# A change to a kernel

A Trainium2 kernel in raw Bass. Each change is traced through the code before it is run; then its result is given, and at the end why.

## The inputs

The reference program's inputs, by name, type and shape:

~~~text
x: float32 [32, 128, 144]
cond_1152: float32 [32, 144]
L0_cond_W_qkv: float32 [144, 432]
L0_cond_b_qkv: float32 [432]
L0_cond_W_proj: float32 [144, 144]
L0_cond_b_proj: float32 [144]
L0_cond_W_fc1: float32 [144, 576]
L0_cond_b_fc1: float32 [576]
L0_cond_W_fc2: float32 [576, 144]
L0_cond_b_fc2: float32 [144]
L0_cond_W_ada: float32 [144, 864]
L0_cond_b_ada: float32 [864]
L1_cond_w_adaln: float32 [144, 864]
L1_cond_b_adaln: float32 [864]
L1_cond_w_qkv: float32 [144, 432]
L1_cond_b_qkv: float32 [432]
L1_cond_w_proj: float32 [144, 144]
L1_cond_b_proj: float32 [144]
L1_cond_w_gate: float32 [144, 4]
L1_cond_w1: float32 [4, 144, 576]
L1_cond_b1: float32 [4, 576]
L1_cond_w2: float32 [4, 576, 144]
L1_cond_b2: float32 [4, 144]
L2_cond_ln1_w: float32 [144]
L2_cond_ln1_b: float32 [144]
L2_cond_wq: float32 [144, 144]
L2_cond_wk: float32 [144, 144]
L2_cond_wv: float32 [144, 144]
L2_cond_wo: float32 [144, 144]
L2_cond_wo_b: float32 [144]
L2_cond_ln2_w: float32 [144]
L2_cond_ln2_b: float32 [144]
L2_cond_fc1_w: float32 [144, 576]
L2_cond_fc1_b: float32 [576]
L2_cond_fc2_w: float32 [576, 144]
L2_cond_fc2_b: float32 [144]
L2_cond_ada_w: float32 [144, 864]
L2_cond_ada_b: float32 [864]
L3_cond_P: float32 [144, 64]
L3_cond_W: float32 [2016, 144]
L3_cond_b: float32 [2016]
~~~

## The kernel

This version passes the check below. Parts that the changes do not touch are left out, as marked.

~~~python
import numpy as np
import concourse.bass as bass
from concourse import mybir
from contextlib import ExitStack
F32 = mybir.dt.float32
F32R = mybir.dt.float32r
ALU = mybir.AluOpType
ACT = mybir.ActivationFunctionType
AX = mybir.AxisListType
NB, T, C = 32, 128, 144
NH, HD = 16, 9
LAYERS = 3
C0 = 128
C1 = C - C0 + 1
S3 = 3 * C1
XW = C0 + S3
G, HG, HP = 4, 4, 32
WQKV = 2 * G * 128 + C
WC = 3 * C
FF = 4 * C
NE = 4
# ... lines 22 to 24 left out
WM = (FF, NE * FF + NE, FF)
WMX = max(WM)
# ... lines 27 to 29 left out
MT = 4
NM = NB // MT
NP = NB // 2
NL = NP + MT // 2
# ... lines 34 to 38 left out
K_ID, K_MQ, K_MK, K_MH, K_MW, K_IOTA, K_EYE, K_SGN, K_LOW = 0, 128, 129, 130, 131, 132, 133, 197, 261
K_N = K_LOW + NE * NE
# ... lines 41 to 48 left out
def program(nc, d, out, gates_dram, skew_dram):
    ctx = ExitStack()
    with ctx:
# ... lines 52 to 56 left out
        K = sb("K", [128, K_N])
        ident = K[:, K_ID:K_ID + 128]
# ... lines 59 to 66 left out
        col1 = sb("col1", [S3, LAYERS, 4, NB])
# ... lines 68 to 70 left out
        Mhi, Mlo = sb("Mhi", [C0, WMX], F32R), sb("Mlo", [C0, WMX], F32R)
        MW3 = sb("MW3", [128, WMX], F32R)
# ... lines 73 to 78 left out
        hs = sb("hs", [S3, MT * 128])
        hshi = sb("hshi", [S3, MT * 128], F32R)
# ... lines 81 to 108 left out
        def raw(n):
            return BIG[:, RAW0:RAW0 + n], BIG[0:S3, RAW0 + n:RAW0 + 2 * n]
# ... lines 111 to 121 left out
        VG = 4
        VB = [sb(f"VB{n}", [128, VG * C]) for n in range(2)]
# ... lines 124 to 143 left out
        PS = [PSA[:, 0:512], PSA[:, 512:1024], PSB[:, 0:512], PSB[:, 512:1024]]
# ... lines 145 to 150 left out
        m_cast, m_split = sem("mlp_weights_cast"), sem("mlp_weights_split")
# ... lines 152 to 156 left out
        s_st0, s_var, s_ln = sem("first_stats"), sem("variance_ready"), sem("rstd_steps")
        xh_ready, xt_done = sem("xh_ready"), sem("xt_done")
# ... lines 159 to 191 left out
        def rstd_part(l, mlp, part):
            return 2 * (2 * l + mlp) + part
# ... lines 194 to 196 left out
        def n_batch(l, mlp):
            return (2 * l + mlp) * NB
        def n_gated(l, mlp):
            return (l + mlp + int(l == 2)) * NB
        def n_h(l, mlp):
            return l * (NP + NM + 1) + mlp * (NP + 1)
# ... lines 203 to 210 left out
        def qkv_bank(pn, s):
            return PS[3 if pn % NP == 0 and s else 4]
# ... lines 213 to 223 left out
        def _(sp):
            sp.dma_start(ctmp[:, 0, :], d["cond_t"][0:C0, :]).then_inc(ld_cond, 16)
            sp.dma_start(ctmp[0:C - C0, 1, :], d["cond_t"][C0:C, :]).then_inc(ld_cond, 16)
            sp.dma_start(K[:, :], d["consts"]).then_inc(ld_cond, 16)
# ... lines 228 to 233 left out
            def load_raw(name, n, s):
                wr, wr3 = raw(n)
                sp.dma_start(wr, d[name][0:C0, :]).then_inc(s, 16)
                for k in range(3):
                    load_rows(sp, wr3[k * C1:(k + 1) * C1, :], d[name], s)
# ... lines 239 to 253 left out
            sp.dma_start(lnc[0:S3, 4:8], d["ln_col"][C0:XW, :]).then_inc(ld_ln, 16)
# ... lines 255 to 258 left out
            for l in range(LAYERS):
                sp.wait_ge(a_split, 2 * l + 2)
                sp.wait_ge(s_cps, LAYERS)
                load_raw(f"wm{l}", WM[l], ld_wm)
# ... lines 263 to 268 left out
                def sp_step(b, u):
                    wait(sp, res_done, n_batch(l, 0) + b - 3)
                    sp.dma_start(gate[:, u, :], gates_dram[cut(b, 1), 2 * l * C:(2 * l + 1) * C]
                                 .broadcast_to([128, C])).then_inc(gate_ld[u], 16)
                def load_mlp_gate(m, par):
                    wait(sp, res_done, n_batch(l, 1) + MT * (m - 1) if m > 1 else n_batch(l, 0))
# ... lines 275 to 285 left out
                sp.wait_ge(m_split, 8 * (l + 1))
# ... lines 287 to 316 left out
        def _(dve):
# ... lines 318 to 348 left out
            def columns(l, ps):
                dve.wait_ge(s_ct, 1 if l == 0 else LAYERS)
                V.tensor_copy(col0[:, l, :, :], ps[:, 0:128].rearrange("p (k n) -> p k n", k=4))
                V.tensor_copy(col1[:, l, :, :], ps[0:S3, 128:256].rearrange("p (k n) -> p k n", k=4)).then_inc(s_cev, 1)
            def columns_rest():
# ... lines 354 to 358 left out
                for ph in range(2):
                    for t, rows, c in ((col0, C0, 0), (col1, S3, 4)):
                        b_ = lnc[0:rows, c + 2 * ph + 1:c + 2 * ph + 2]
                        last = V.scalar_tensor_tensor(t[0:rows, L2, 2 * ph, :], t[0:rows, L2, 2 * ph + 1, :], b_,
                                                      t[0:rows, L2, 2 * ph, :], ALU.mult, ALU.add)
                last.then_inc(s_cln, 1)
                dve.wait_ge(s_cln, 1)
                for ph in range(2):
                    for t, rows, c in ((col0, C0, 0), (col1, S3, 4)):
                        last = V.tensor_scalar(t[0:rows, L2, 2 * ph + 1, :], t[0:rows, L2, 2 * ph + 1, :],
                                               lnc[0:rows, c + 2 * ph:c + 2 * ph + 1], None, ALU.mult)
                last.then_inc(s_cln, 1)
            def qkv_split(l):
                wr, wr3 = raw(WQKV)
                dve.wait_ge(a_cast, 2 * l + 2)
                (qk, v), (qk3, v3) = compact(wr, C0), compact(wr3, S3)
                hi, lo, w3 = (t[:, 0:2 * C].rearrange("p (h w) -> p h w", w=HD) for t in (Ahi, Alo, AW3))
                V.tensor_tensor(lo, qk, hi.bitcast(F32), ALU.subtract)
                V.tensor_tensor(Alo[:, 2 * C:WC], v, Ahi[:, 2 * C:WC].bitcast(F32), ALU.subtract).then_inc(a_split, 1)
                m = K[0:S3, K_MW:K_MW + 1]
# ... lines 379 to 392 stand in the diff
                if k == 0:
                    dve.wait_ge(s_st0, n) if l + mlp == 0 else dve.wait_ge(res_done, n_batch(l, mlp) - NB + n)
                    V.tensor_tensor(mean[:, at], st6[:, at, 1], st6[:, at, 4], ALU.add)
                    V.tensor_tensor(rtmp[:, 0, at], st6[:, at, 1], st6[:, at, 4], ALU.subtract)
                    V.tensor_tensor(var[:, at], st6[:, at, 2], st6[:, at, 5], ALU.add).then_inc(s_var, 1)
                elif k == 1:
                    dve.wait_ge(s_var, 3 * r + 1)
                    V.tensor_scalar(mean[:, at], mean[:, at], 0.5, None, ALU.mult)
                    V.tensor_scalar(var[:, at], var[:, at], 1.0 / C, EPS[l], ALU.mult, ALU.add)
                    V.tensor_tensor(rtmp[:, 0, at], rtmp[:, 0, at], rtmp[:, 0, at], ALU.mult).then_inc(s_var, 1)
                elif k == 2:
                    dve.wait_ge(s_var, 3 * r + 2)
                    V.scalar_tensor_tensor(var[:, at], rtmp[:, 0, at], 0.25, var[:, at], ALU.mult, ALU.add).then_inc(s_var, 1)
                elif k == 3:
                    dve.wait_ge(s_var, 3 * r + 3)
                    bits = var[:, at].bitcast(mybir.dt.int32)
                    V.tensor_scalar(rtmp[:, 1, at].bitcast(mybir.dt.int32), bits, -0.5, float(RSQRT_BITS), ALU.mult, ALU.add)
                    V.tensor_scalar(var[:, at], var[:, at], -0.5, None, ALU.mult).then_inc(s_ln, 1)
                else:
                    y, new = rtmp[:, 1, at], rstd[:, at] if k == 12 else rtmp[:, 1, at]
                    dve.wait_ge(s_ln, 10 * r + k - 3)
                    if k % 3 == 1:
                        V.tensor_tensor(rtmp[:, 2, at], y, y, ALU.mult).then_inc(s_ln, 1)
                    elif k % 3 == 2:
                        V.tensor_tensor(rtmp[:, 2, at], rtmp[:, 2, at], var[:, at], ALU.mult).then_inc(s_ln, 1)
                    else:
                        V.scalar_tensor_tensor(new, rtmp[:, 2, at], 1.5, y, ALU.add, ALU.mult).then_inc(s_ln, 1)
            def deviations(l, mlp, part):
                for k in range(13):
                    deviation(l, mlp, part, k)
                dve.wait_ge(s_ln, 10 * rstd_part(l, mlp, part) + 10)
            def normalise(b, slot):
                mu, rs = mean[:, cut(b, 1)], rstd[:, cut(b, 1)]
                V.tensor_scalar(xh[:, slot, 0:C0], xb(b, 0, C0), mu, rs, ALU.subtract, ALU.mult)
                tail = xh[:, slot, C0:XW].rearrange("p (k c) -> p k c", k=3)[:, :, 0:C1 - 1]
                src = xb(b, C0, C).rearrange("p (o c) -> p o c", o=1).broadcast_to([128, 3, C1 - 1])
                V.tensor_scalar(tail, src, mu, rs, ALU.subtract, ALU.mult).then_inc(xh_ready, 1)
            def low_parts(par, n0, n1):
                V.tensor_tensor(hlo[:, par, n0:n1], hf[:, n0:n1], hhi[:, par, n0:n1].bitcast(F32), ALU.subtract)
                V.scalar_tensor_tensor(h3[0:S3, par, n0:n1], hshi[:, n0:n1].bitcast(F32), K[0:S3, K_MH:K_MH + 1], hs[:, n0:n1],
# ... lines 433 to 441 left out
            def attention(l):
                def h_second(P):
                    dve.wait_ge(hhi_ready, n_h(l, 0) + P + 1)
                    n0 = 256 * (P == NP + 1)
                    low_parts(0 if P >= NP else P % 2, n0, n0 + 256)
                def qk_low(pn, s):
                    dve.wait_ge(v_ev, 2 * pn + s + 1)
                    ps = qkv_bank(pn, s)[:, 0:2 * C].rearrange("p (k h w) -> p k h w", k=2, h=NH)
                    for k, at in ((0, 2 * HD), (1, HD)):
                        last = V.tensor_tensor(qt[:, s, k, :, at:at + HD], ps[:, k], qt[:, s, k, :, 0:HD].bitcast(F32), ALU.subtract)
# ... lines 452 to 457 left out
                def max_row(b, u):
                    dve.wait_ge(mt_done, NB * l + b + 1)
                    q = Q[:, u // 2, :, (u % 2) * 128:(u % 2) * 128 + 128]
                    V.tensor_tensor(q, q.bitcast(F32), PS[5][:, 0:128].rearrange("p (o n) -> p o n", o=1).broadcast_to([128, G, 128]),
                                    ALU.add).then_inc(mrow, 1)
                def back_heads(b):
                    rows = tail_bank(b)[:, 0:256].rearrange("p (s w) -> p s w", w=HP)[:, :, 0:2 * (HD + 1)]
                    return rows.rearrange("p s (j w) -> p s j w", j=2)
                def inverse_sums(b, u):
                    dve.wait_ge(otr_done, NB * l + b + 1)
                    V.reciprocal(rsum[:, u % 2, :].rearrange("p (s j) -> p s j", j=2), back_heads(b)[:, :, :, HD]).then_inc(rs_done, 1)
                def normalise_out(b, u):
                    dve.wait_ge(rs_done, NB * l + b + 1)
                    V.tensor_tensor(oq[:, u % 2, 0:C].rearrange("p (s j w) -> p s j w", j=2, w=HD),
                                    back_heads(b)[:, :, :, 0:HD],
                                    rsum[:, u % 2, :].rearrange("p (s j o) -> p s j o", j=2, o=1).broadcast_to([128, 8, 2, HD]),
# ... lines 474 to 480 stand in the diff
                        if dev:
                            deviation(*dev, k)
                    e, o = 2 * i, 2 * i + 1
                    if at(0):
                        row_max(e, 0)
                    step(0)
                    if 0 <= i + 1 < NL:
                        h_second(i + 1)
                    if stats:
                        first_stats(stats)
                    if late:
                        late(0)
                    step(1)
# ... lines 494 to 499 stand in the diff
                        late(1)
                    step(3)
                    if 0 <= o - 4 < NB:
                        inverse_sums(o - 4, o % 2)
                        normalise_out(o - 4, o % 2)
                    step(4)
                    if at(-1):
                        qk_low(NP * l + i + 1, 0)
                    step(5)
                    if at(0):
                        max_row(e, e % 4)
                    if late:
                        late(2)
                    step(6)
                    if 0 <= i + 2 < NL:
                        normalise((e + 4) % NB, e % 4)
# ... lines 516 to 519 left out
                    if late:
                        late(3)
# ... lines 522 to 533 left out
                        normalise_out(e - 2, e % 2)
                    step(12)
                    if at(0):
                        max_row(o, o % 4)
                    if 0 <= o - 4 < NB:
                        update(o - 4)
                    if at(-1):
                        qk_low(NP * l + i + 1, 1)
                    if dev:
                        dve.wait_ge(s_ln, 10 * rstd_part(*dev) + 10)
                def gated_at(b, u):
                    dve.wait_ge(y_done, NB * l + b + 1)
                    dve.wait_ge(gate_ld[u], 16 * (NB // 4 * l + b // 4 + 1))
                    gated(tail_bank(b)[:, 0:C], gate[:, u, :], b)
                def passage(rows, low):
                    b = NB - 4
# ... lines 550 to 555 stand in the diff
                    update(b + 1)
                    inverse_sums(b + 2, 0)
                    normalise_out(b + 2, 0)
                    inverse_sums(b + 3, 1)
                    normalise_out(b + 3, 1)
                    gated_at(b + 2, 2)
                    update(b + 2)
                    if l != 1:
                        rows(2, 0)
                        low(1, 1)
                    gated_at(b + 3, 3)
                    if l == 1:
                        low(1, 1)
                    update(b + 3)
                return pair, qk_low, h_second, passage
            def mlp(l, nxt):
# ... lines 572 to 580 left out
                def router(m, first):
# ... lines 582 to 590 left out
                    low = K[:, K_LOW:K_N].rearrange("p (o e j) -> p o e j", o=1, e=NE).broadcast_to([128, MT, NE, NE])
# ... lines 592 to 622 left out
                    V.tensor_tensor(df, m0, m1, ALU.subtract).then_inc(g_steps, 1)
                    V.tensor_tensor(t0, r0, r1, ALU.subtract)
                    V.tensor_tensor(t1, r0, r1, ALU.add).then_inc(g_steps, 1)
                cw = rt[:, 240:256]
                def exponent_start():
                    dve.wait_ge(sk_ld, 64)
                    dve.wait_ge(pv_done, 2 * NB)
                    sgn = K[:, K_SGN:K_SGN + RD].rearrange("p (o j) -> p o j", o=1).broadcast_to([128, NHALF, RD])
# ... lines 631 to 645 left out
                def exponent_out(k):
# ... lines 647 to 660 left out
                    elif k == 4:
# ... lines 662 to 665 left out
                        V.tensor_tensor(A, A2, A3, ALU.subtract).then_inc(r_ev, 1)
# ... lines 667 to 677 left out
                def expert_sums(m, e, batches, gate_par=None, gr=None):
                    if l != 1 and batches[0] == 0:
                        wait(dve, res_done, n_batch(l, 1) + MT * m)
# ... lines 681 to 705 left out
                def mlp_out(m, par, gr, part=range(MT)):
                    last_n = (n_unit(l) + EXPERTS[l] * (m + 1)) * MT
                    n0 = n_batch(l, 1) + MT * m
# ... lines 709 to 724 left out
                def mlp_step(m, par):
# ... lines 726 to 764 left out
                    next_low(NP * (l + 1), 0)
                    expert_sums(m, 2, range(1, 2))
                    next_low(NP * (l + 1), 1)
# ... lines 768 to 789 left out
                def dense_step(m, par):
                    gr_out = (m - 1) // 2
                    turned = l == LAYERS - 1 and m >= 2
                    if m == 0:
                        dve.wait_ge(pv_done, NB * (l + 1))
                        V.memset(hm[64:65, HM_SLOT[0][9], :], 1.0).then_inc(hm_ones, 1)
                        for k in range(4):
                            deviation(l, 1, 1, k)
                        return
                    if m == 1:
                        expert_sums(0, 0, range(1), 0, 0)
                        for k in range(4, 8):
                            deviation(l, 1, 1, k)
# ... lines 803 to 807 left out
                        for k in range(8, 13):
                            deviation(l, 1, 1, k)
# ... lines 810 to 812 left out
                        dve.wait_ge(s_ln, 10 * rstd_part(l, 1, 1) + 10)
# ... lines 814 to 845 left out
                    if m == 7 and nxt:
                        next_low(NP * (l + 1), 0)
                        next_low(NP * (l + 1), 1)
                return mlp_rows, mlp_low, mlp_step if l == 1 else dense_step, mlp_out
            attentions = [attention(l) for l in range(LAYERS)]
            for l in range(LAYERS):
                pair, passage = attentions[l][0], attentions[l][3]
                rows, low, step, mlp_out = mlp(l, attentions[l + 1] if l + 1 < LAYERS else None)
                if l == 0:
                    constant_parts()
                    first_stats(0)
                    columns(0, PS[1])
                    deviations(0, 0, 0)
                    pair(-2)
                    qkv_split(0)
                    dve.wait_ge(h3_set, 1)
                    pair(-1, stats=1)
                    V.memset(MW3[:, :].bitcast(F32), 0.0).then_inc(s_const, 1)
                    first_stats(2)
                    first_stats(3)
# ... lines 866 to 880 stand in the diff
                before = mlp_out
        @block.scalar
        def _(act):
            S = nc.scalar
            act.wait_ge(ld_cond, 48)
            S.activation(ctmp[:, 2, :], ctmp[:, 0, :], ACT.Exp, scale=-1.0).then_inc(s_e, 1)
            S.activation(ctmp[0:C - C0, 3, :], ctmp[0:C - C0, 1, :], ACT.Exp, scale=-1.0).then_inc(s_e, 1)
            wr, wr3 = raw(WQKV)
            act.dma_start(wr, d["wqkv0"][0:C0, :]).then_inc(ld_wq, 16)
            for k in range(3):
                load_rows(act, wr3[k * C1:(k + 1) * C1, :], d["wqkv0"], ld_wq)
            act.wait_ge(s_const, 2)
            def column_rows(l, ps):
                act.wait_ge(s_cps, l + 1)
                S.activation(crow[:, l, :], ps[:, 0:XW], ACT.Identity, bias=onec[:, 0:1]).then_inc(s_crow, 1)
            column_rows(0, PS[0])
            act.wait_ge(q_ps, 1)
            S.activation(QA[:, :], PS[6][:, 0:C], ACT.Copy).then_inc(q_at, 1)
            act.dma_start(AG0, d["ada_gate"][0:C0, :]).then_inc(ld_gw, 16)
            load_rows(act, AG1, d["ada_gate"], ld_gw)
# ... lines 901 to 914 stand in the diff
                wait(act, qkv_ps, NB * l)
                for t, (qk, v) in ((Ahi, compact(wr, C0)), (AW3[0:S3, :], compact(wr3, S3))):
                    S.activation(t[:, 0:2 * C].rearrange("p (h w) -> p h w", w=HD), qk, ACT.Copy)
                    S.activation(t[:, 2 * C:WC], v, ACT.Copy).then_inc(a_cast, 1)
            def setup_rest():
                act.wait_ge(s_cps, LAYERS)
                column_rows(1, PS[7][:, 0:XW])
                column_rows(2, PS[7][:, 256:256 + XW])
                act.wait_ge(s_gps, 1)
                S.activation(gate_rows, PS[6][:, 0:GT], ACT.Copy).then_inc(s_gev, 1)
            def skew_copies():
                act.wait_ge(sk_ps, 2)
                for h in range(2):
                    S.activation(SV[:, h * 512:(h + 1) * 512], PS[2 + h][:, :], ACT.Copy).then_inc(sk_ev, 1)
            def attention(l):
                def h_modulate(P):
                    act.wait_ge(xt_done, n_h(l, 0) + P + 1)
                    wait(act, h_ready, n_h(l, 0) + P)
                    n0, kind = 256 * (P == NP + 1), 2 * (P >= NP)
                    for s in range(2):
                        b = (2 * P + s) % NB
                        S.activation(hf[:, n0 + s * 128:n0 + (s + 1) * 128], PS[5][:, s * 128:(s + 1) * 128], ACT.Identity,
                                     scale=col0[:, l, kind + 1, b:b + 1], bias=col0[:, l, kind, b:b + 1])
                        last = S.activation(hs[:, n0 + s * 128:n0 + (s + 1) * 128], PS[5][0:S3, 256 + s * 128:256 + (s + 1) * 128],
                                            ACT.Identity, scale=col1[:, l, kind + 1, b:b + 1], bias=col1[:, l, kind, b:b + 1])
                    last.then_inc(hf_ready, 1)
                def h_high(P):
                    act.wait_ge(hf_ready, n_h(l, 0) + P + 1)
                    if P >= 2:
                        act.wait_ge(qkv_ps, 2 * (NP * l + min(P, NP) - 1))
                    else:
                        wait(act, f1_done, n_f1(l) - FTOT[l - 1] * (1 - P))
                    n0 = 256 * (P == NP + 1)
                    S.activation(hhi[:, 0 if P >= NP else P % 2, n0:n0 + 256], hf[:, n0:n0 + 256], ACT.Copy)
                    S.activation(hshi[:, n0:n0 + 256], hs[:, n0:n0 + 256], ACT.Copy).then_inc(hhi_ready, 1)
                def qkv_high(pn, s):
# ... lines 951 to 955 left out
                    if pn % NP == 0:
                        act.wait_ge(va_zero, 1) if l < 2 else act.wait_ge(va_set, 2)
                    src = ps[:, 0:2 * C].rearrange("p (k h w) -> p k h w", k=2, h=NH)
                    S.activation(qt[:, s, :, :, 0:HD], src, ACT.Copy).then_inc(qk_hi, 1)
                    S.activation(V_heads(n % 4), ps[:, 2 * C:WC].rearrange("p (j h w) -> p j h w", j=2, h=8), ACT.Copy)\
                        .then_inc(v_ev, 1)
                def qk_double(pn, s):
                    n = 2 * pn + s
                    act.wait_ge(qk_hi, n + 1)
                    S.activation(qt_dup[s], qt[:, s, :, :, 0:HD].bitcast(F32), ACT.Copy).then_inc(qk_dup, 1)
                def qk_copy(pn, j):
# ... lines 967 to 969 left out
                    S.activation((Q, KK)[j % 2][:, pn % 2, :, s * 128:(s + 1) * 128],
                                 turn_bank(pn, j)[:, :].rearrange("p (g n) -> p g n", g=G), ACT.Copy).then_inc(qk_rd, 1)
                def exps(b, u, a):
                    act.wait_ge(s2_done, 2 * (NB * l + b) + 2 - a)
                    if b == 0:
                        wait(act, f2_done, n_unit(l) * MT)
                    if l == 1 and b == 0:
                        act.wait_ge(sk_st, 64)
                    wait(act, pv_done, NB * l + b - 1)
                    S.activation(PT[:, u % 2, a, :], PSB[:, :], ACT.Exp, scale=float(HD) ** -0.5).then_inc(exp_done, 1)
                def out_copy(b, u):
                    n = NB * l + b
                    act.wait_ge(pv_done, n + 1)
                    wait(act, otr_done, n - 1)
                    S.activation(OTs[:, u % 2, :], PS[6][:, 0:256], ACT.Copy).then_inc(ot_ev, 1)
                def oT_copy(b, u):
                    n = NB * l + b
                    act.wait_ge(ot2_done, n + 1)
# ... lines 988 to 994 stand in the diff
                    last = 0 <= o - 2 < NB
                    if 0 <= i + 1 < NL:
                        h_high(i + 1)
                    if at(0):
                        qk_double(pn, 1)
                    if rest:
                        rest()
                    if at(2):
                        oT_copy(e - 4, e % 2)
                    if last:
                        exps(o - 2, o % 2, 1)
                    if at(0):
                        qk_copy(pn, 2)
                    if at(1):
# ... lines 1009 to 1014 stand in the diff
                    if last:
                        exps(o - 2, o % 2, 0)
                    if 0 <= o - 4 < NB:
                        oT_copy(o - 4, o % 2)
                    if at(-1):
                        qk_copy(pn + 1, 0)
                    if at(0):
                        exps(e, e % 2, 1)
                    if at(-1):
                        qk_copy(pn + 1, 1)
                    if 0 <= i + 2 < NL:
                        h_modulate(i + 2)
                    if last:
                        out_copy(o - 2, o % 2)
                    if at(0):
                        exps(e, e % 2, 0)
                    if at(-1):
                        qkv_high(pn + 1, 1)
                def passage(gelus, modulate, cast):
                    b = NB - 4
                    h_high(NL - 1)
# ... lines 1036 to 1048 left out
                    cast(1, 1)
                return pair, h_modulate, h_high, qkv_high, qk_double, qk_copy, passage
            def mlp(l, nxt):
                if nxt:
                    next_pair, next_modulate, next_high, next_qkv_high, next_double, next_copy, next_passage = nxt
                def next_first():
                    for s in range(2):
                        next_qkv_high(NP * (l + 1), s)
                    next_double(NP * (l + 1), 0)
                    for j in range(2):
                        next_copy(NP * (l + 1), j)
                    next_modulate(1)
                gelu = ACT.Gelu if l == 2 else ACT.Gelu_apprx_tanh
                def mlp_modulate(m, part=range(MT)):
# ... lines 1063 to 1065 left out
                    for s in part:
                        b, at = MT * m + s, slice(s * 128, (s + 1) * 128)
                        S.activation(hf[:, at], PS[5][:, at], ACT.Identity,
                                     scale=col0[:, l, 3, cut(b, 1)], bias=col0[:, l, 2, cut(b, 1)])
                        last = S.activation(hs[:, at], PS[4][0:S3, at], ACT.Identity,
# ... lines 1071 to 1073 left out
                def mlp_cast_h(m, par):
                    act.wait_ge(hf_ready, n_h(l, 1) + m + 1)
                    wait(act, f1_done, n_f1(l) + FTOT[l] * (m - 1))
                    S.activation(hhi[:, par, :], hf[:, :], ACT.Copy)
                    S.activation(hshi[:, :], hs[:, :], ACT.Copy).then_inc(hhi_ready, 1)
# ... lines 1079 to 1081 left out
                def gelus(m, par, e, part=None):
                    j0 = sum(FTILES[l][:e])
                    for j in range(j0, j0 + FTILES[l][e]) if part is None else part:
# ... lines 1085 to 1092 left out
                        S.activation(hm[0:rows, slot, :], PS[(par * FTOT[l] + j) % 2][0:rows, :], gelu).then_inc(gelu_done, 1)
                def mlp_step(m, par):
# ... lines 1095 to 1099 left out
                    S.activation(logits, PS[2][0:NE, :], ACT.Copy).then_inc(g_row, 1)
# ... lines 1101 to 1103 left out
                    S.activation(rt[:, 236:240], rt[:, 232:236], ACT.Tanh).then_inc(g_th, 1)
# ... lines 1105 to 1115 left out
                def x_copy(q):
# ... lines 1117 to 1119 left out
                    S.activation(xT0[:, at:at + 512], PS[2][:, :], ACT.Copy)
                    S.activation(xT1[:, at:at + 512], PS[3][:, :], ACT.Copy).then_inc(t_ev, 1)
                def zr_copy(q):
                    act.wait_ge(yy_ps, q + 1)
                    wait(act, o_ps, 2 * (q - 1))
                    S.activation(ys[0:RD, (q % 2) * 256:(q % 2 + 1) * 256], PS[2][0:RD, 0:256], ACT.Copy).then_inc(yy_ev, 1)
# ... lines 1126 to 1150 left out
                    gelus(m, par, 0, range(2 if m else 4, FT))
                    if m == 0:
                        mlp_high(2, 0)
                    if m == 2 and nxt:
                        qkv_cast(l + 1)
                    if m + 1 == NM and l == 0:
                        skew_copies()
                    if m + 1 == NM and nxt:
                        next_first()
                return gelus, mlp_modulate, mlp_cast_h, (dense_step, mlp_step, last_step)[l]
            attentions = [attention(l) for l in range(LAYERS)]
            qkv_cast(0)
            for l in range(LAYERS):
                pair = attentions[l][0]
                gelus, modulate, cast, step = mlp(l, attentions[l + 1] if l + 1 < LAYERS else None)
                if l == 0:
# ... lines 1167 to 1175 stand in the diff
        @block.tensor
        def _(pe):
            mm = nc.tensor.matmul
            def column_products(l, ps):
                for src, s, first in ((AC0, sc0, True), (AC1, sc1, False)):
                    for kind in range(4):
                        last = mm(ps[kind * NB:(kind + 1) * NB, 0:XW], s[:, :], src[l][:, kind * XW:(kind + 1) * XW],
                                  start=first, stop=not first)
                last.then_inc(s_cps, 1)
            def columns_turn(l, ps):
                pe.wait_ge(s_crow, l + 1)
                nc.tensor.transpose(ps[:, 0:128], crow[:, l, 0:C0], ident)
                nc.tensor.transpose(ps[0:S3, 128:256], crow[:, l, C0:XW], ident).then_inc(s_ct, 1)
            def gate_products():
                pe.wait_ge(ld_gw, 48)
                for src, s, first in ((AG0, sc0, True), (AG1, sc1, False)):
# ... lines 1192 to 1203 left out
            def keep_warm(bank, n):
                for _ in range(n):
                    mm(bank[:, 0:256], ident, K[:, 0:256], start=True, stop=True)
            pe.wait_ge(ld_cond, 48)
            pe.wait_ge(s_silu, 4)
            pe.wait_ge(ld_ada0, 48)
            column_products(0, PS[0])
            pe.wait_ge(q_ld, 64)
            nc.tensor.transpose(PS[6][:, 0:C0], QP[:, 0, :], ident)
            nc.tensor.transpose(PS[6][:, C0:C], QP[0:C - C0, 1, :], ident[0:C - C0, 0:C - C0]).then_inc(q_ps, 1)
            columns_turn(0, PS[1])
            keep_warm(PS[2], 5)
            def split_product(o, weights, w, par, n0, n, weights_moving=False):
                high, low, stacked = weights
                pairs = ((high[:, w], hhi[:, par, n0:n0 + n]), (low[:, w], hhi[:, par, n0:n0 + n]),
                         (high[:, w], hlo[:, par, n0:n0 + n]), (stacked[:, w], h3[:, par, n0:n0 + n]))
                for k, (a, b) in enumerate(pairs):
                    if weights_moving:
                        a, b = b, a
                    last = mm(o, a, b, start=(k == 0), stop=(k == 3))
# ... lines 1224 to 1230 stand in the diff
                        pe.wait_ge(mrow, NB * l + 2 * P - 3)
                    for s in range(2):
                        slot = 2 * par + s
                        nc.tensor.transpose(PS[5][:, s * 128:(s + 1) * 128], xh[:, slot, 0:C0], ident)
                        last = nc.tensor.transpose(PS[5][0:S3, 256 + s * 128:256 + (s + 1) * 128], xh[:, slot, C0:XW], ident)
                    last.then_inc(xt_done, 1)
                def qkv_product(P, s):
                    pn = NP * l + P
                    pe.wait_ge(h_ready, n_h(l, 0) + P + 1)
                    if P:
                        pe.wait_ge(qk_rd, 4 * pn - 1 + 3 * s)
                    else:
                        wait(pe, qk_rd, 4 * pn)
                        pe.wait_ge(a_split, 2 * l + 2)
                        if l == 1 and s == 1:
                            pe.wait_ge(sk_ev, 2)
                    split_product(qkv_bank(pn, s)[:, 0:WC], (Ahi, Alo, AW3), slice(0, WC), P % 2, s * 128, 128,
                                  weights_moving=True).then_inc(qkv_ps, 1)
                def qk_turned(P, j):
                    pn, s = NP * l + P, j // 2
# ... lines 1251 to 1254 left out
                    elif j == 3:
                        pe.wait_ge(mrow, NB * l + 2 * P) if P else pe.wait_ge(hf_ready, n_h(l, 0) + 2)
# ... lines 1257 to 1260 left out
                def scores(b1, b2, a):
                    if b1 is not None:
                        wait(pe, max_done, 2 * (NB * l + b1) + a)
                    if b2 is not None:
                        pe.wait_ge(mrow, NB * l + b2 + 1)
                        wait(pe, exp_done, 2 * (NB * l + b2) + a)
                    for g in range(G):
                        for r in range(2):
                            if b1 is not None:
# ... lines 1270 to 1274 left out
                            if b2 is not None:
# ... lines 1276 to 1296 left out
                def max_turn(b):
                    pe.wait_ge(max_done, 2 * (NB * l + b + 1))
                    if b % 2 == 0:
                        pe.wait_ge(qk_rd, 4 * (NP * l + b // 2 + 1))
# ... lines 1301 to 1321 left out
                def pair(i):
# ... lines 1323 to 1331 left out
                    if now:
                        pe.wait_ge(qk_rd, 4 * (NP * l + i) + 2)
# ... lines 1334 to 1336 left out
                    if i == 0:
                        keep_warm(PS[2], 3)
# ... lines 1339 to 1344 left out
                    if i == 0 and l == 0:
                        keep_warm(PS[2], 5)
# ... lines 1347 to 1349 left out
                    elif i == NP - 1:
                        pe.wait_ge(qk_rd, 4 * (NP * l + i) + 3)
                        keep_warm(PS[4], 3)
# ... lines 1353 to 1358 left out
                    if 0 <= o - 4 < NB:
                        out_turn(o - 4, o % 2)
                    if i == 0:
                        keep_warm(PS[2], 2)
                    if at(-1):
                        qk_turned(i + 1, 0)
                    elif i == NP - 1:
                        keep_warm(PS[4], 2)
                    if now:
                        pe.wait_ge(qk_rd, 4 * (NP * l + i + 1))
                        scores(o, e, 0)
                    if 0 <= o - 4 < NB:
                        project(o - 4, o % 2)
                    if at(-1):
                        qk_turned(i + 1, 1)
                    elif i == NP - 1:
# ... lines 1375 to 1380 stand in the diff
                        pv(o - 2, (o - 2) % 4, 0)
                    if at(1):
                        out_back(e - 2, e % 2)
                    if at(-1):
                        qkv_product(i + 1, 1)
                    elif i == NP - 1:
                        keep_warm(PS[4], 3)
                    if now:
                        max_turn(o)
                def passage(first, turn_rows):
                    b = NB - 4
                    pv(b + 2, 2, 1)
                    out_turn(b, 0)
                    scores(None, b + 3, 0)
                    pv(b + 2, 2, 0)
                    project(b, 0)
                    scores(None, b + 3, 1)
                    turn_rows(1, 1)
                    out_back(b + 1, 1)
                    pe.wait_ge(m_split, 8 * (l + 1))
                    pe.wait_ge(h_ready, n_h(l, 0) + NL)
# ... lines 1402 to 1418 left out
                return pair, turn, qkv_product, qk_turned, passage
            def mlp(l, nxt):
                if nxt:
                    next_pair, next_turn, next_product, next_qk, next_passage = nxt
                def turn_rows(m, par):
                    pe.wait_ge(xh_ready, n_batch(l, 1) + MT * (m + 1))
                    pe.wait_ge(hf_ready, n_h(l, 1) + m)
                    if m == 1:
                        pe.wait_ge(mrow, NB * (l + 1))
                        pe.wait_ge(qk_rd, 4 * NP * (l + 1))
                    for s in range(MT):
                        slot = MT * par + s
                        nc.tensor.transpose(PS[5][:, s * 128:(s + 1) * 128], xh[:, slot, 0:C0], ident)
                        last = nc.tensor.transpose(PS[4][0:S3, s * 128:(s + 1) * 128], xh[:, slot, C0:XW], ident)
                    last.then_inc(xt_done, 1)
                def first(m, par, e, part=None):
                    j0 = sum(FTILES[l][:e])
                    for j in range(j0, j0 + FTILES[l][e]) if part is None else (j0 + part,):
# ... lines 1437 to 1440 left out
                        split_product(PS[(par * FTOT[l] + j) % 2][0:rows, :], (Mhi, Mlo, MW3), slice(w0, w0 + rows), par, 0, 512)\
# ... lines 1442 to 1463 left out
                def router(m, par):
                    if m > 1:
                        pe.wait_ge(r_ev, 6 if m == 2 else n_exp(min(3 * (m - 1) - 1, 4 + 2 * SQUARINGS) - 1))
                    split_product(PS[2][0:NE, :], (Mhi, Mlo, MW3), slice(NE * FF, WM[1]), par, 0, 512).then_inc(g_tp, 1)
# ... lines 1468 to 1472 left out
                def second(m, par, e, part=None):
                    t0 = (9 * e) // 2
                    pe.wait_ge(gelu_done, n_f1(l) + FTOT[l] * m + min(t0 + FT, FTOT[l]))
                    for s in range(MT) if part is None else (part,):
# ... lines 1477 to 1530 left out
                def x_turn(q):
                    pe.wait_ge(res_done, n_batch(l, 1) + MT * (q + 1))
# ... lines 1533 to 1568 left out
                def dense_step(m, par):
# ... lines 1570 to 1575 left out
                    for k in range(FT):
# ... lines 1577 to 1584 left out
                        if turned:
# ... lines 1586 to 1593 left out
                            if m > NM and 1 < k < 4 or m == NM and k == 4:
                                keep_warm(PS[0], 3)
# ... lines 1596 to 1606 left out
            for l in range(LAYERS):
                pair = attentions[l][0]
                first, turn_rows, step = mlp(l, attentions[l + 1] if l + 1 < LAYERS else None)
                if l == 0:
                    pair(-2)
                    keep_warm(PS[2], 4)
                    pair(-1)
                    pe.wait_ge(ld_ada, 96)
                    column_products(1, PS[7][:, 0:XW])
                    column_products(2, PS[7][:, 256:256 + XW])
                    gate_products()
                for i in range(NP):
                    if i == 0:
                        pe.wait_ge(va_zero, 2)
                        pe.wait_ge(va_set, 1 if l < 2 else 3)
                        wait(pe, gelu_done, n_f1(l))
                    if i == 1:
                        pe.wait_ge(ld_wp, 288 * (l + 1))
                        wait(pe, acc_done, n_unit(l) * MT)
                    pair(i)
                    if l == 0 and i == 0:
# ... lines 1628 to 1633 stand in the diff
                for m in range(NM + (1, 0, 2)[l]):
                    step(m, m % 2)
        @block.gpsimd
        def _(pool):
            R = nc.gpsimd
            for k in range(2):
                pool.dma_start(QP[:, 0, k * RD:(k + 1) * RD], d["P"][0:C0, :]).then_inc(q_ld, 16)
                pool.dma_start(QP[0:C - C0, 1, k * RD:(k + 1) * RD], d["P"][C0:C, :]).then_inc(q_ld, 16)
            R.memset(UT[:, RD:C], 0.0)
            R.memset(qc[:, 0:1], 0.5)
            R.memset(qc[:, 1:2], -1.0).then_inc(q_step, 1)
            pool.wait_ge(ld_cond, 48)
            R.tensor_scalar(UT[:, 0:RD], K[:, K_SGN:K_SGN + RD], 0.0, None, ALU.is_equal).then_inc(q_step, 1)
            R.memset(h3[:, :, :].bitcast(F32), 0.0).then_inc(h3_set, 1)
            R.memset(qt[:, :, :, :, :].bitcast(F32), 0.0).then_inc(qt_set, 1)
            R.memset(VA[:, :, :, :], 0.0).then_inc(va_zero, 1)
            pool.wait_ge(qt_set, 1)
# ... lines 1651 to 1682 left out
            def reflect(k):
                v = QB[k % 2]
                pivot, below = v[:, k:k + 1], K[:, K_SGN + k:K_SGN + k + 1]
# ... lines 1686 to 1702 left out
                link(R.tensor_tensor(QA[:, k + 1:C], QA[:, k + 1:C], qupd[:, k + 1:C], ALU.subtract))
# ... lines 1704 to 1712 left out
            def unreflect(k, v):
# ... lines 1714 to 1716 left out
                link(R.tensor_tensor(UT[:, k:C], UT[:, k:C], qupd[:, k:C], ALU.subtract))
# ... lines 1718 to 1720 left out
            for g in reversed(range(NG)):
                vb, k0 = VB[g % 2], g * VG
                pool.wait_ge(v_ld[g % 2], 16 * ((NG - 1 - g) // 2 + 1))
                link(R.tensor_copy(vb[:, k0:k0 + (VG - 1) * (C + 1) + 1:C + 1], qdiag[:, k0:k0 + VG]))
                for j in reversed(range(VG)):
                    unreflect(k0 + j, vb[:, j * C:(j + 1) * C])
# ... lines 1727 to 1737 left out
def _constants():
# ... lines 1739 to 1743 left out
    k[:, K_MH] = -((p >= 2 * C1) & (p < S3)).astype(np.float32)
    k[:, K_MW] = -((p >= C1) & (p < 2 * C1)).astype(np.float32)
# ... lines 1746 to 1751 left out
def _layout(a):
# ... lines 1753 to 1757 left out
    for w, b in ada:
        wb = np.concatenate([w, b[None]], 0).reshape(C + 1, 6, C)
        gates += [wb[:, 2], wb[:, 5]]
        for kind in (0, 1, 3, 4):
            t = z((C + 1, 3, C1), np.float32)
            t[:, :, :C - C0] = wb[:, kind, None, C0:]
            cols += [wb[:, kind, :C0], t.reshape(C + 1, S3)]
# ... lines 1765 to 1796 left out
        at = (e % 2) * 64
# ... lines 1798 to 1806 left out
    r["P"] = a["L3_cond_P"]
# ... lines 1808 to 1822 left out
~~~

## The check

Each version is built for the chip and then run in the instruction-level simulator with its race detector on. The run must end, and the outputs must be finite and agree with the reference within bounds. A version can fail by a data race, a semaphore race, a deadlock, NaN or inf, wrong values, a read of memory that it has not written, or a refusal by the build. The simulator fills memory that was never written with NaN and refuses most reads of bytes that still belong to an earlier tile. The race detector takes semaphore waits and drains, with what follows from them, as order. Queue order serves between TensorE's matmuls and transposes, except in the row-tile case below; on another engine it does not order a compute instruction's write after an earlier compute instruction's read, whatever the distance. It also counts as data races, when nothing orders them, two engines on one PSUM bank and 32-partition quadrant, reads included; two matmuls from different row tiles of one tiling mode into one bank and quadrant; and two Pool instructions in which different Q7 cores both read or both write the same 16 partitions, the cores being counted from each operand's start partition. A wait on an engine's compute instruction covers its earlier compute instructions. Most reads of SBUF or PSUM bytes last written under another tensor's name are refused, padding included.

## Change 1, to the kernel above

~~~diff
--- before.py
+++ after.py
@@ -379,14 +379,16 @@
                 V.scalar_tensor_tensor(w3[0:S3], w3[0:S3].bitcast(F32), m, qk3, ALU.mult, ALU.add)
                 V.scalar_tensor_tensor(AW3[0:S3, 2 * C:WC], AW3[0:S3, 2 * C:WC].bitcast(F32), m, v3, ALU.mult, ALU.add)\
                     .then_inc(a_split, 1)
-            def mlp_split(l, q):
-                n = WM[l]
+            def mlp_split(l, n8):
+                q, n = n8 // 2, WM[l]
                 wr, wr3 = raw(n)
                 at = slice(q * n // 4, (q + 1) * n // 4)
-                dve.wait_ge(m_cast, 2 * (4 * l + q + 1))
-                V.tensor_tensor(Mlo[:, at], wr[:, at], Mhi[:, at].bitcast(F32), ALU.subtract).then_inc(m_split, 1)
-                V.scalar_tensor_tensor(MW3[0:S3, at], MW3[0:S3, at].bitcast(F32), K[0:S3, K_MW:K_MW + 1], wr3[:, at],
-                                       ALU.mult, ALU.add).then_inc(m_split, 1)
+                dve.wait_ge(m_cast, 8 * l + n8 + 1)
+                if n8 % 2 == 0:
+                    V.tensor_tensor(Mlo[:, at], wr[:, at], Mhi[:, at].bitcast(F32), ALU.subtract).then_inc(m_split, 1)
+                else:
+                    V.scalar_tensor_tensor(MW3[0:S3, at], MW3[0:S3, at].bitcast(F32), K[0:S3, K_MW:K_MW + 1], wr3[:, at],
+                                           ALU.mult, ALU.add).then_inc(m_split, 1)
             def deviation(l, mlp, part, k):
                 r = rstd_part(l, mlp, part)
                 n, at = rstd_batches(l, mlp, part)
@@ -474,7 +476,7 @@
                                     ALU.mult).then_inc(norm_done, 1)
                 def update(b):
                     added(n_gated(l, 0) + b, n_batch(l, 0) + b, b)
-                def pair(i, dev=None, stats=None, late=None):
+                def pair(i, dev=None, stats=None, late=None, devs=None, split=None):
                     def at(lag):
                         return 0 <= i - lag < NB // 2
                     def step(k):
@@ -494,6 +496,13 @@
                     if at(2):
                         gated_at(e - 4, e % 4)
                     step(2)
+                    if split is not None:
+                        mlp_split(l, split)
+                    if devs:
+                        for k in range(*devs[3]):
+                            deviation(*devs[:3], k)
+                        if devs[3][1] == 13:
+                            dve.wait_ge(s_ln, 10 * rstd_part(*devs[:3]) + 10)
                     if at(0):
                         row_max(e, 1)
                     if late:
@@ -550,6 +559,7 @@
                     h_second(NL - 1)
                     gated_at(b, 0)
                     update(b)
+                    rows(1, 1, range(2, MT))
                     inverse_sums(b + 1, 1)
                     normalise_out(b + 1, 1)
                     gated_at(b + 1, 1)
@@ -866,15 +876,16 @@
                 def late(s):
                     before(NM - 1, (NM - 1) % 2, (NM - 1) // 2, range(s, s + 1))
                 for i in range(NP):
-                    pair(i, late=late if l == 2 and i == 0 else None, dev=(l, 0, 1) if i == 1 else (l, 1, 0) if i == 11 else None)
+                    k0 = i - 1 if l and 1 <= i < 5 else i - 10
+                    devs = (l, int(i >= 10), int(i < 10), (0, 4, 7, 10, 13)[k0:k0 + 2]) if 0 <= k0 < 4 else None
+                    pair(i, late=late if l == 2 and i == 0 else None, dev=(l, 0, 1) if i == 1 and l == 0 else None,
+                         devs=devs, split=i - 3 if 3 <= i < 11 else None)
                     if l == 0 and i == 0:
                         columns_rest()
                     if l != 1 and i == 0:
                         V.memset(hm[64:65, HM_SLOT[0][4], :], 1.0).then_inc(hm_ones, 1)
-                    if i in (3, 4, 5, 6):
-                        mlp_split(l, i - 3)
-                    if i >= NP - 2:
-                        rows(1, 1, range(2 * (i - NP + 2), 2 * (i - NP + 3)))
+                    if i == NP - 1:
+                        rows(1, 1, range(2))
                 passage(rows, low)
                 for m in range(NM + (1, 0, 2)[l]):
                     step(m, m % 2)
@@ -901,14 +912,16 @@
             for l in (1, 2):
                 act.dma_start(AC0[l], d["ada_col"][0:C0, l * AC:(l + 1) * AC]).then_inc(ld_ada, 16)
                 load_rows(act, AC1[l], d["ada_col"][:, l * AC:(l + 1) * AC], ld_ada)
-            def mlp_cast(l, q):
-                n = WM[l]
+            def mlp_cast(l, n8):
+                q, n = n8 // 2, WM[l]
                 wr, wr3 = raw(n)
                 at = slice(q * n // 4, (q + 1) * n // 4)
                 act.wait_ge(ld_wm, 112 * (l + 1))
                 act.wait_ge(s_const, 3)
-                S.activation(Mhi[:, at], wr[:, at], ACT.Copy).then_inc(m_cast, 1)
-                S.activation(MW3[0:S3, at], wr3[:, at], ACT.Copy).then_inc(m_cast, 1)
+                if n8 % 2 == 0:
+                    S.activation(Mhi[:, at], wr[:, at], ACT.Copy).then_inc(m_cast, 1)
+                else:
+                    S.activation(MW3[0:S3, at], wr3[:, at], ACT.Copy).then_inc(m_cast, 1)
             def qkv_cast(l):
                 wr, wr3 = raw(WQKV)
                 act.wait_ge(ld_wq, 112 * (l + 1))
@@ -988,7 +1001,7 @@
                     wait(act, y_done, n - 1)
                     S.activation(oT[:, u % 2, 0:128], tail_bank(b)[:, 0:128], ACT.Copy)
                     S.activation(oT[0:C1, u % 2, 128:256], tail_bank(b)[0:C1, 128:256], ACT.Copy).then_inc(oT_ev, 1)
-                def pair(i, rest=None):
+                def pair(i, rest=None, cast=None):
                     def at(lag):
                         return 0 <= i - lag < NB // 2
                     e, o, pn = 2 * i, 2 * i + 1, NP * l + i
@@ -1009,6 +1022,8 @@
                         out_copy(e - 2, e % 2)
                     if at(0):
                         qk_copy(pn, 3)
+                    if cast is not None:
+                        mlp_cast(l, cast)
                     if at(-1):
                         qkv_high(pn + 1, 0)
                         qk_double(pn + 1, 0)
@@ -1167,9 +1182,7 @@
                     pair(-2)
                     pair(-1)
                 for i in range(NP):
-                    pair(i, rest=setup_rest if l == 0 and i == 0 else None)
-                    if i in (2, 3, 4, 5):
-                        mlp_cast(l, i - 2)
+                    pair(i, rest=setup_rest if l == 0 and i == 0 else None, cast=i - 2 if 2 <= i < 10 else None)
                 attentions[l][6](gelus, modulate, cast)
                 for m in range(NM + 2 * (l == LAYERS - 1)):
                     step(m, m % 2)
@@ -1224,7 +1237,7 @@
                 return last
             def attention(l):
                 def turn(P, par):
-                    pe.wait_ge(xh_ready, n_batch(l, 0) + 2 * P + (4 if P == NL - 1 else 2))
+                    pe.wait_ge(xh_ready, n_batch(l, 0) + 2 * P + 2)
                     if P < 2:
                         wait(pe, hf_ready, n_h(l, 0) + P)
                     else:
@@ -1375,6 +1388,8 @@
                         keep_warm(PS[4], 2)
                     if 0 <= i + 2 < NL:
                         turn(i + 2, i % 2)
+                    if i == 0:
+                        keep_warm(PS[6][:, 256:512], 4)
                     if now:
                         scores(o, e, 1)
                     if before:
@@ -1628,6 +1643,7 @@
                         pe.wait_ge(s_crow, LAYERS)
                         columns_turn(1, PS[7][:, 0:256])
                         columns_turn(2, PS[7][:, 256:512])
+                        keep_warm(PS[6][:, 256:512], 7)
                         pe.wait_ge(s_cev, LAYERS)
                 attentions[l][4](first, turn_rows)
                 pe.wait_ge(ld_w2, (16, 48, 64)[l])
~~~

### Trace

1. Hunks in order.
 - (a) DVE `mlp_split(l, n8)`: one of eight halves per call. It touches `Mlo`, `MW3`, `m_cast` and `m_split`.
 - (b) DVE `pair` gains `devs` and `split`, run after `step(2)`.
 - (c) `passage` gains `rows(1, 1, range(2, MT))` after `update(b)`: xh slots 6 and 7, `xh_ready`.
 - (d) The DVE main loop spreads deviations over pairs 1 to 4 (l > 0) and 10 to 13, splits over pairs 3 to 10, and puts rows 0 and 1 of m=1 after pair 15.
 - (e) ACT `mlp_cast(l, n8)`, called inside pairs 2 to 9.
 - (f) PE `turn` waits for `2 * P + 2` for every P.
 - (g) PE adds four `keep_warm(PS[6][:, 256:512])` matmuls in pair 0 of each layer, and seven after `columns_turn(2, ...)` in layer 0.

2. Do the cast and split counts meet? Old: each quarter q raised `m_cast` twice. New: n8 even raises it after `Mhi`, odd after `MW3`, so cast n8 gives 8l+n8+1. The split waits `m_cast, 8 * l + n8 + 1`. For l=0, n8=0 the wait is 1 and for n8=7 it is 8; for l=2, n8=7 it is 24. An even split reads `Mhi` of its quarter, cast by that increment. An odd split reads `MW3[0:S3, at]`, also cast by that increment. Quarter q = n8 // 2 gives 0,0,1,1,2,2,3,3, so all columns are covered once. `m_split` still gains 8 per layer, which is what `pe.wait_ge(m_split, 8 * (l + 1))` needs.

3. Can DVE stall on a cast? Split n8 sits in DVE pair n8+3 and its cast in ACT pair n8+2. ACT pair 9 casts n8=7 and DVE pair 10 takes it. The cast waits `ld_wm`, whose load stands at the head of SP's loop body behind `a_split` and `s_cps`. For l=0 both come before PE's and DVE's pair 0. `s_const` reaches 3 with DVE's memsets ahead of the loop. No cycle appears. ACT overwrites `Mhi` no earlier than before, and DVE writes `Mlo` later.

4. SP waits `m_split, 8 * (l + 1)`, now met in DVE pair 10 instead of after pair 6. Could SP hold back a gate load that DVE needs first? By that split DVE has passed `gated_at(16)`. The lines placing that wait among the `sp_step` calls are left out. It precedes work that reuses the raw region for the next layer. No printed line shows a gate load behind it, so this remains a residual risk.

5. Deviations (l,1,0): i=10 gives k0=0 and (0,4); i=11 gives (4,7); i=12 gives (7,10); i=13 gives (10,13) and the final wait 10r+10. All k from 0 to 12 run once. r orders as 4l, 4l+1, 4l+2, 4l+3, and (l,0,1) still precedes (l,1,0), so the `s_var` and `s_ln` counts stay in order. k=3 plus k=4..12 give ten `s_ln` increments.

6. k=0 waits `res_done, n_batch(l, 1) - NB + n`, now in pair 10. Before it, pairs up to 9 have updated through batch o-4 = 15, so 16 batches are in. Is n at most 16? `rstd_batches` is left out. The dense step finishes part 1 in m=1, and m=1's rows can reach batch 15 at most, which fits part 0 = 16 batches. An n of 17 or 18 would have passed before and would stall now, but nothing printed points to one.

7. Who reads mean and rstd of batches 0 to 15 while they change in pairs 10 to 13? `normalise((e + 4) % NB)` reads 24 at i=10 and 30 at i=13, and wraps to 0 at i=14. The wait 10r+10 in pair 13 precedes that. Old reads of batches 0 to 15 ended by pair 5 (e+4=14), and DVE's own later waits order them.

8. Deviations (l,0,1) for l = 1, 2 finish in pair 4. Pairs 2 to 4 normalise batches 8 to 13, so part 1 must start at 14 or later. Layer 0 keeps the one-pair form, where the first statistics come in groups. The boundary for later layers is left out. A boundary at 8 would give stale rstd there. The unequal treatment of l=0 fits a boundary of 16, whose first use is pair 6. Not established by a line, but not contradicted. `st6` of batches 16 and up is read in pair 1, before attention updates them.

9. `turn` at P = NL-1 = 17. Old: 34 normalisations by pair 14, two rows, then two more, making 38 = 2·17+4. New: the two rows come after pair 15, so normalisations reach 36 = 2·17+2 with P=17's slots written. Then rows give 38 and passage gives 40. `turn_rows(1, 1)` waits `n_batch(l, 1) + MT * 2`, i.e. 32+8 = 40 relative. The counts agree.

10. Can passage deadlock? PE reaches `turn_rows(1, 1)` after `out_turn(b)` and `project(b)`. DVE needs `y_done` of batch 28 for `gated_at(b, 0)`, which that `project` supplies. `normalise_out(28)` ran in pair 15 (e-2 = 28). `h_second(NL-1)` needs ACT's first passage call, `h_high(NL - 1)`. Rows then follow, ahead of `inverse_sums(b + 1)`, whose `out_back(b + 1)` PE issues after `turn_rows`. No cycle.

11. `keep_warm` in PS[6], layer 0. ACT reads `PS[6][:, 0:GT]` in `setup_rest`. Is that read over? PE in pair 0 waited `qk_rd, 4 * (NP * l + i + 1)` = 4, raised by `qk_copy(pn, 3)`, which ACT issues after `rest()`. That wait covers the read. `QA`'s read is older still. The seven later ones come before PS[6] is next written in pair 1. Slice width 256 equals `bank[:, 0:256]`, and the fp32 operands are those already in use.

12. Layers 1 and 2: the main loop waits `acc_done, n_unit(l) * MT` only before pair 1, and the new matmuls come ahead of it. Do they hit MLP sums still being read? In l=2, DVE runs `late(0..3)` inside pair 0. The new matmuls follow `turn(2)`, which waits `xh_ready` = base + 6, i.e. `normalise` of batches 4 and 5. DVE issues `late(0)`, `late(1)`, `late(2)` before `normalise((e + 4) % NB)`, so DVE's reads up to there are covered. `late(3)` is printed after the first normalise and possibly after the second.

13. Which bank holds batch s=3 of the sums? Four outputs of 144 columns need 576, hence two banks. Banks 0 and 1 take `first`, 2 and 3 router and x work, 4 and 5 the turned rows; this leaves 6 and 7. Two per bank, by s // 2 or s % 2, puts s=3 in bank 7 both ways. PS[6]'s last reader is then s=1 or s=2, covered by step 12. For l=1 DVE finished every `mlp_out` before pair 0, so the same wait covers them. The bank map itself is left out.

14. Do the cleared bits matter? The Trainium skill's PSUM page says a start matmul clears the whole bank's bits in the written quadrants. No group is open in PS[6] in pair 0: `pv` on this layer starts in pair 1, and `gate_products` ended before the loop. TensorE queue order covers the writes.

15. Weighing: every printed count closes. The riskiest new access is the `keep_warm` write to PS[6] in layer 2's pair 0, ahead of the `acc_done` wait; it is closed by `turn`'s `pe.wait_ge(xh_ready, n_batch(l, 0) + 2 * P + 2)`. Residual risks are the bank of s=3, the statistics boundaries and the place of SP's wait. The forecast is a pass.

Verdict before the run: it passes the check (chance of passing: 77 in 100).

### Result

The version passed the check. It also gave the right result on a Trainium2 chip.

## Why change 1 passed

A near version deadlocked:

~~~text
DeadlockException: Deadlock detected!
simulate(): machine quiescent with 10 timeline(s) still parked — deadlock:
  Core 0: PE waits for DVE, DVE waits for PE.
  The program has branches, so an instruction said to be still to come may never run.
  Core 0: PE is stuck at I-12320 (EventSemaphore, just before kernel.py:1247): xh_ready (Sem132) is 36 and must be >= 38. DVE I-1654 (TensorScalarPtr, kernel.py:431) would add 1, but comes 8 instructions after I-1641, where DVE is stuck; 155 more instructions would add to it.
[cut]
~~~

From that version to this one:

~~~diff
--- before.py
+++ after.py
@@ -1238,5 +1238,5 @@
             def attention(l):
                 def turn(P, par):
-                    pe.wait_ge(xh_ready, n_batch(l, 0) + 2 * P + (4 if P == NL - 1 else 2))
+                    pe.wait_ge(xh_ready, n_batch(l, 0) + 2 * P + 2)
                     if P < 2:
                         wait(pe, hf_ready, n_h(l, 0) + P)
~~~

The place most easily broken is `turn(17, ...)`, issued in PE's pair 15 by `turn(i + 2, i % 2)`. It waits on a running count of `xh_ready`. DVE pairs -2 to 15 call `normalise` twice each: 18 × 2 = 36.

The old DVE loop also issued two `rows` after pair 14. The last pair's normalisations then ended at 34 + 2 + 2 = 38, hence the old constant 4. This change moves the first rows behind pair 15, so the batches of P = 17 are complete at 2·17 + 2 = 36. The wait `n_batch(l, 0) + 2 * P + 2` asks exactly that.

The near version kept `(4 if P == NL - 1 else 2)`. Its message says `xh_ready` "is 36 and must be >= 38". The next increment, I-1654, lies behind I-1641, where DVE waits for PE. PE cannot go on to `scores(o, e, 1)` and the work after it. Which DVE wait I-1641 is goes unnamed; likely one in the rest of pair 15 for that PE work.

The deciding rule comes from the code and the message: a cumulative wait may not count increments that the other engine issues only after waiting for work behind that wait.

The trace in hindsight. The forecast was right. Step 9 decided it: 36 for `turn`, then 38 after the first two rows and 40 for `turn_rows`, all correct on recount.

Step 8 is false in "part 1 must start at 14 or later". The final wait in pair 4 precedes that pair's `normalise` of batches 12 and 13, so the bound is 12.

Step 3 is false in "ACT overwrites `Mhi` no earlier than before, and DVE writes `Mlo` later". For quarter 0 the cast now stands inside ACT's pair 2 instead of after it, and the split inside DVE's pair 3 instead of after it, so both come earlier; only the later quarters move back. This does no harm, because PE issues the previous layer's matmuls on these weights before its own pair 0, and ACT and DVE have waited for this layer's PE work by then.

Steps 4, 6, 8 and 13 rest on left-out lines: SP's order, `rstd_batches` and the bank map. So does step 14's "starts in pair 1", since parts of PE's `pair` are not printed. The simulator pass settles these doubts for the simulator: SP's wait closes no cycle, the statistics boundaries hold, and the new PS[6] writes race with nothing. The chip run shows only that its result was right.

To carry over. When calls that raise a cumulative semaphore are moved past other increments of it, recount every wait on it, special-case constants included, and check that the last increment counted is issued before its engine needs anything behind that wait.
